# A change to a kernel

A Trainium2 kernel in raw Bass. Each change is traced through the code before it is run; then its result is given, and at the end why.

## The inputs

From the reference program:

~~~python
kernel_name = 'mk_conv_preact_d2_conv_nchw256_r4_9e6244'
_drawn_inputs = setup_inputs
def setup_inputs(seed: int=0):
    np.random.seed(seed)
    _w = jnp.asarray
    def _rec_inputs():
        import jax
        import jax.numpy as jnp
        _gk = jax.random.key(seed)
        x = -0.000125 + 0.9999 * jax.random.normal(jax.random.fold_in(_gk, 1), (2, 64, 64, 64), jnp.float32)
        return x
    x = _rec_inputs()
    def _L0_conv_setup():
        import jax, jax.numpy as jnp
        import numpy as np
        B, N, D = (2, 64, 64)
        key = jax.random.key(seed)
        ks = jax.random.split(key, 9)
        s = 1.0 / np.sqrt(D)
        return {'pair_repr': jax.random.normal(ks[0], (B, N, N, D), dtype=jnp.float32), 'Wa': jax.random.uniform(ks[1], (D, D), jnp.float32, -s, s), 'ba': jax.random.uniform(ks[2], (D,), jnp.float32, -s, s), 'Wb': jax.random.uniform(ks[3], (D, D), jnp.float32, -s, s), 'bb': jax.random.uniform(ks[4], (D,), jnp.float32, -s, s), 'Wg': jax.random.uniform(ks[5], (D, D), jnp.float32, -s, s), 'bg': jax.random.uniform(ks[6], (D,), jnp.float32, -s, s), 'Wo': jax.random.uniform(ks[7], (D, D), jnp.float32, -s, s), 'bo': jax.random.uniform(ks[8], (D,), jnp.float32, -s, s)}
    _L0_conv_all = _L0_conv_setup()
    _L0_conv_in = {k: v for k, v in _L0_conv_all.items() if k in ('Wa', 'ba', 'Wb', 'bb', 'Wg', 'bg', 'Wo', 'bo')}
    del _L0_conv_all
    def _L1_conv_setup():
        import jax, jax.numpy as jnp
        import numpy as np
        from jax import lax
        B, C, H, W = (8, 64, 32, 32)
        KS = 4
        key = jax.random.key(seed)
        x = jax.random.normal(key, (B, C, H, W), dtype=jnp.float32)
        k1 = jnp.array([1.0, 3.0, 3.0, 1.0], dtype=jnp.float32)
        k2 = jnp.outer(k1, k1)
        k2 = k2 / k2.sum() * 4.0
        filt = jnp.broadcast_to(k2[None, None, :, :], (C, 1, KS, KS)).astype(jnp.float32)
        return {'x': x, 'filt': filt}
    _L1_conv_all = _L1_conv_setup()
    _L1_conv_in = {k: v for k, v in _L1_conv_all.items() if k in ('filt',)}
    del _L1_conv_all
    return {'x': x, 'L0_conv_Wa': _L0_conv_in['Wa'], 'L0_conv_ba': _L0_conv_in['ba'], 'L0_conv_Wb': _L0_conv_in['Wb'], 'L0_conv_bb': _L0_conv_in['bb'], 'L0_conv_Wg': _L0_conv_in['Wg'], 'L0_conv_bg': _L0_conv_in['bg'], 'L0_conv_Wo': _L0_conv_in['Wo'], 'L0_conv_bo': _L0_conv_in['bo'], 'L1_conv_filt': _L1_conv_in['filt']}
def setup_inputs(seed=0):
    import zlib
    import numpy as np
    out = dict(_drawn_inputs(seed))
    spreads = {}
    factors = {}
    for name, (base, spread) in spreads.items():
        noise = np.random.default_rng([zlib.crc32(name.encode()), seed]).standard_normal(out[name].shape)
        drawn = base * np.exp(spread * noise) if base else spread * noise
        out[name] = jnp.asarray(drawn.astype(out[name].dtype))
    for name, factor in factors.items():
        out[name] = (out[name] * factor).astype(out[name].dtype)
    return out
~~~

## The kernel

This version passes the check below. Parts that the changes do not touch are left out, as marked.

~~~python
import numpy as np
import concourse.bass as bass
from concourse import mybir
from contextlib import ExitStack
WAVES = 4
ROWS = 8
CH = 4
TAPS = 16
def place():
    p = np.arange(128)
    return p // 8, p % 8
def mask_columns():
    p = np.arange(128)
    c, q = place()
    average = (c[:, None] // 2 == c[None, :] // 2) / 16.0
    above = (p[:, None] == p[None, :] + 1) & (q[None, :] != 7)
    bottom = average * (q == 7)[None, :]
    return [m.astype(np.float32) for m in (average, np.eye(128), above, bottom)]
def parameter_columns(Wa, ba, Wb, bb, Wg, bg, Wo, bo, filt):
# ... lines 20 to 23 left out
    rows = np.tile(np.concatenate([bb, bo])[None, :], (128, 1))
    channel = 16 * np.arange(WAVES)[None, :] + place()[0][:, None]
    taps = filt.reshape(64, TAPS)[channel].reshape(128, WAVES * TAPS)
    return [wa, wg, wb, wo, cols, rows, taps]
def preact_pair_mix_blur(nc, x, params, out):
# ... lines 29 to 31 left out
    B, C, H, D = x.shape
    UNITS = 2 * WAVES
    LAST = WAVES - 1
    EPS = 1e-5
# ... lines 36 to 38 left out
    with ctx:
        def sb(name, shape):
            return ctx.enter_context(nc.sbuf_tensor(name, shape, fp32))
        def pb(name, shape):
            return ctx.enter_context(nc.psum_tensor(name, shape, fp32))
        def sem(name):
            return ctx.enter_context(nc.semaphore(name))
        par = sb("par", [128, params.shape[1]])
        ends = np.cumsum([0, 128, 128, 128, 128, 64, 64, 64, 64, 2, 2 * D, WAVES * TAPS]).tolist()
        average, ident, above, bottom, W_A, W_G, W_B, W_O, bcol, brow, ftap = (
            par[:, a:b] for a, b in zip(ends, ends[1:]))
        IDENT, MASKS = ends[1:3]
        bb = brow[:, 0:D].rearrange("p (b n d) -> p b n d", b=1, n=1)
        bo = brow[:, D:2 * D].rearrange("p (n d) -> p n d", n=1)
# ... lines 53 to 62 stand in the diff
        rt = sb("rt", [128, WAVES, ROWS * 128])
        at = sb("at", [128, 2, 2, CH, D])
        bsb = sb("bsb", [128, 2, 2, CH, D])
        gate = sb("gate", [128, 2, 2, 256])
        zt = sb("zt", [128, WAVES, ROWS * 128])
        x1 = sb("x1", [128, WAVES, 2, ROWS + 1, D + 1])
        x1b = sb("x1b", [128, ROWS, D])
        y = sb("y", [128, WAVES, 2, ROWS, D])
        prod = sb("prod", [128, 2, 2, ROWS, D])
        part = sb("part", [128, 2, WAVES, 2, 6])
        mv = sb("mv", [128, 2, WAVES, 2, 2])
        minus = sb("minus", [128, 2, 2, WAVES, 2])
        nmu = minus[:, :, 0, :, :]
        dev = sb("dev", [128, 2, WAVES, 2])
        square = sb("square", [128, 2, WAVES, 2])
        veps = sb("veps", [128, 2, WAVES, 2])
        rstd = sb("rstd", [128, 2, WAVES, 2])
        coef = sb("coef", [128, WAVES, 2, 5])
        terms = sb("terms", [128, WAVES, 2, 5])
        beta = coef[:, :, :, 4]
# ... lines 83 to 89 stand in the diff
        ps_ab = pb("ps_ab", [128, 2, 512])
        ps_ot = pb("ps_ot", [128, 2, 512])
        ps_f = pb("ps_f", [128, 512])
        ps_s = pb("ps_s", [128, 512])
        last_acc = ps_ab[:, 1, :].rearrange("p (r d) -> p r d", d=D)
        MEANS, SQUARES, COPY = 0, 16, 24
        def below(w):
            return (ps_ot[:, 0, 0:2 * D] if w == LAST else ps_f[:, 0:2 * D]).rearrange("p (b d) -> p b d", b=2)
        ident_in, masks_in, params_in = sem("ident_in"), sem("masks_in"), sem("params_in")
        xs_in = [[sem(f"xs_in{w}_{b}") for b in range(2)] for w in range(WAVES)]
# ... lines 100 to 102 left out
        to_stat, stat_done, veps_ready = sem("to_stat"), sem("stat_done"), sem("veps_ready")
        images_done, centred, mu_ready = sem("images_done"), sem("centred"), sem("mu_ready")
        minus_ready = sem("minus_ready")
        rstd_done, gn_ready, xb_ready = sem("rstd_done"), sem("gn_ready"), sem("xb_ready")
        sums_ready, squares_ready = sem("sums_ready"), sem("squares_ready")
        t_done, rt_ready, rt0_ready = sem("t_done"), sem("rt_ready"), sem("rt0_ready")
# ... lines 109 to 115 left out
        pad_ready, halo_done, halo_ready = sem("pad_ready"), sem("halo_done"), sem("halo_ready")
        coef_ready, prod_ready = sem("coef_ready"), sem("prod_ready")
        base0_ready, base1_ready = sem("base0_ready"), sem("base1_ready")
        right_ready = sem("right_ready")
        add_done, y_dve = sem("add_done"), sem("y_dve")
        last_base, last_sum, last_shift = sem("last_base"), sem("last_sum"), sem("last_shift")
        block = ctx.enter_context(nc.Block())
        XJOBS = [range(0, 1), range(1, 2), range(2, 4)]
        X1JOB = len(XJOBS)
        def nth(job, step):
            return 2 * job + step + 1
        def given(job, step):
            return 2 * (job - 1 if job > 1 else job) + step + 1
        def job_of(tile, job):
            k, ws = (0, XJOBS[job]) if job < X1JOB else (1, range(job - X1JOB, job - X1JOB + 1))
            cols = tile[:, k, ws.start:ws.stop]
            return cols.rearrange("p w b -> p (w b)") if len(cols.shape) == 3 else cols.rearrange("p w b s -> p (w b) s")
        def both_of(job):
            k, ws = (0, XJOBS[job]) if job < X1JOB else (1, range(job - X1JOB, job - X1JOB + 1))
            return minus[:, k, :, ws.start:ws.stop, :].rearrange("p s w b -> p s (w b)")
        def columns(job):
            return 2 * len(XJOBS[job]) if job < X1JOB else 2
        def unit_of(wave, n):
            return wave.rearrange("p (r t n x) -> p n t r x", r=ROWS, t=2, n=2)[:, n]
        def by_row(half):
            return half.rearrange("p t (r x) -> p t r x", r=ROWS)
        def rows_of(wave, n):
            return wave.rearrange("p (i r q) -> p i r q", r=ROWS, q=8)[:, :, 4 * n:4 * n + 4, :]
        def by_image(bank):
            return bank.rearrange("p (r i q) -> p i r q", r=4, q=8)
        @block.sync
        def _(sp):
# ... lines 148 to 163 left out
            for w in range(LAST):
                for b in range(2):
                    sp.wait_ge(add_done, 2 * w + b + 1)
# ... lines 167 to 172 left out
        def _(pool):
            own_steps = [0]
            def link(ins):
                own_steps[0] += 1
                ins.then_inc(pool_step, 1)
                pool.wait_ge(pool_step, own_steps[0])
            def inverse_root(job):
                pool.wait_ge(veps_ready, job + 1)
                nc.gpsimd.tensor_tensor(job_of(rstd, job), job_of(veps, job), half[:, 0:columns(job)],
                                        ALU.pow).then_inc(rstd_done, 1)
            def filter_coefs(w):
                inverse_root(X1JOB + w)
                pool.wait_ge(rstd_done, X1JOB + w + 1)
                pool.wait_ge(nt_ready, w + 1)
                last = nc.gpsimd.tensor_tensor(
                    coef[:, w, :, :], terms[:, w, :, :],
                    rstd[:, 1, w, :].rearrange("p (b o) -> p b o", o=1).broadcast_to([128, 2, 5]), ALU.mult)
                if w < LAST:
                    link(last)
                    last = nc.gpsimd.tensor_scalar(coef[:, w, :, 0], coef[:, w, :, 0], 1.0, 1.0, ALU.add, ALU.mult)
                last.then_inc(coef_ready, 1)
            def filter_base(w):
                pool.wait_ge(coef_ready, w + 1)
                nc.gpsimd.tensor_scalar(y[:, w, 0, :, :], x1[:, w, 0, 0:ROWS, 0:D], coef[:, w, 0, 0:1], beta[:, w, 0:1],
                                        ALU.mult, ALU.add).then_inc(base0_ready, 1)
            def normalise(w):
                for b in range(2):
                    last = nc.gpsimd.tensor_scalar(gn[:, w, :, b, :], xs[:, w, b, :, :], nmu[:, 0, w, b:b + 1],
                                                   rstd[:, 0, w, b:b + 1], ALU.add, ALU.mult)
                last.then_inc(gn_ready, 1)
            def add_bo(w):
                for b in range(2):
                    pool.wait_ge(xs_in[w][b], 16)
                    nc.gpsimd.tensor_tensor(xb[:, w, b, :, :], xs[:, w, b, :, :],
                                            bo.broadcast_to([128, ROWS, D]), ALU.add).then_inc(xb_ready, 1)
            def add_product(w, b, k):
                n = 2 * w + b
                pool.wait_ge(prod_ready, 2 * n + k + 1)
                return nc.gpsimd.tensor_tensor(y[:, w, b, :, :], y[:, w, b, :, :], prod[:, n % 2, k, :, :], ALU.add)
            def add_products(w, b):
                pool.wait_ge(right_ready, 2 * w + b + 1)
                link(add_product(w, b, 0))
# ... lines 215 to 250 stand in the diff
        def _(act):
            act.wait_ge(half_set, 1)
            nc.scalar.activation(warm[:], half[:, 0:1], ACT.Sigmoid)
            def transposed_out(w, n):
                act.wait_ge(t_done, 2 * w + n + 1)
                nc.scalar.activation(rows_of(rt[:, w, :], n), by_image(ps_ot[:, n, :]), ACT.Copy).then_inc(rt_ready, 1)
            def a_out(g):
                act.wait_ge(a_done, g + 1)
                if g >= 2:
                    act.wait_ge(ab_done, g - 1)
                nc.scalar.activation(at[:, g % 2, :, :, :].rearrange("p b c j -> p b (c j)"), ps_ag[:, :, 0:256],
                                     ACT.Identity, bias=bcol[:, 0:1]).then_inc(at_ready, 1)
            def gate_out(g):
                act.wait_ge(g_done, g + 1)
                if g >= 2:
                    act.wait_ge(zt_ready, g - 1)
                nc.scalar.activation(gate[:, g % 2, :, :], ps_ag[:, :, 256:512], ACT.Sigmoid, bias=bcol[:, 1:2]).then_inc(gate_ready, 1)
            def halo_row(w):
# ... lines 269 to 275 stand in the diff
                                     ACT.Copy, scale=-1.0).then_inc(pad_ready, 1)
                nc.scalar.activation(terms[:, w, :, 4], nmu[:, 1, w, :], ACT.Copy,
                                     scale=tsum[:, w:w + 1]).then_inc(nt_ready, 1)
            def filter_base1(w):
                act.wait_ge(coef_ready, w + 1)
                if w >= 1:
                    act.wait_ge(right_ready, 2 * w)
                nc.scalar.activation(ps_f[:].rearrange("p (r d) -> p r d", d=D), x1[:, w, 1, 0:ROWS, 0:D], ACT.Identity,
                                     bias=beta[:, w, 1:2], scale=coef[:, w, 1, 0:1]).then_inc(base1_ready, 1)
            def filter_product(w, b, k):
                n = 2 * w + b
                act.wait_ge(coef_ready, w + 1)
                act.wait_ge(halo_ready, w + 1)
                if n >= 2:
                    act.wait_ge(add_done, n - 1)
                nc.scalar.activation(prod[:, n % 2, k, :, :], x1[:, w, b, 1:ROWS + 1, k:D + k], ACT.Copy,
                                     scale=coef[:, w, b, k + 2:k + 3]).then_inc(prod_ready, 1)
            for b in range(2):
                act.wait_ge(xs_in[1][b], 16)
                last = nc.scalar.activation(prod[:, 0, b, :, :], xs[:, 1, b, :, :], ACT.Copy, accum_out=sums[:, b:b + 1])
# ... lines 296 to 302 stand in the diff
            last.then_inc(squares_ready, 1)
            act.wait_ge(params_in, 16)
            for g in range(UNITS):
                w, n = divmod(g, 2)
                if n == 0:
                    a_out(g)
                    if g == 0:
                        for b in range(2):
                            last = nc.scalar.activation(terms[:, :, b, 0:4].rearrange("p w (a b) -> p w a b", b=2),
# ... lines 312 to 347 stand in the diff
            nc.scalar.activation(prod[:, 1, 1, :, :], x1[:, LAST, 0, 1:ROWS + 1, 0:D], ACT.Identity,
                                 bias=terms[:, LAST, 0, 4:5], scale=taps[:, LAST, 2:3]).then_inc(last_shift, 1)
            filter_product(LAST - 1, 1, 0)
            act.wait_ge(coef_ready, WAVES)
            nc.scalar.activation(x1b[:], x1[:, LAST, 1, 0:ROWS, 0:D], ACT.Identity,
                                 bias=beta[:, LAST, 1:2]).then_inc(last_base, 1)
        @block.vector
        def _(dve):
            steps = [0]
            def link(ins):
                steps[0] += 1
                ins.then_inc(dve_step, 1)
                dve.wait_ge(dve_step, steps[0])
# ... lines 361 to 363 left out
            def x1_part(w, b):
                dve.wait_ge(x1_ready, 2 * w + b + 1)
                ins = nc.vector.bn_stats(part[:, 1, w, b, :], x1[:, w, b, 0:ROWS, 0:D])
                if b == 1:
                    link(ins)
            def aggregate(job):
                for n in range(columns(job)):
                    last = nc.vector.bn_aggr(job_of(mv, job)[:, n, :], job_of(part, job)[:, n, :])
                last.then_inc(to_stat, 1)
            def deviation(job):
                n = columns(job)
                mean = ps_s[:, MEANS:MEANS + n]
                dve.wait_ge(stat_done, nth(job, 0))
                nc.vector.tensor_scalar(both_of(job), ps_s[:, MEANS:MEANS + 16].rearrange("p (s n) -> p s n", s=2)[:, :, 0:n],
                                        -1.0, None, ALU.mult).then_inc(minus_ready, 1)
                nc.vector.tensor_tensor(job_of(dev, job), job_of(mv, job)[:, :, 0], mean, ALU.subtract)
# ... lines 380 to 397 stand in the diff
                if job == 1:
                    nc.vector.tensor_scalar(job_of(veps, job), ps_s[:, SQUARES:SQUARES + n], 1.0 / (ROWS * D), EPS,
                                            ALU.mult, ALU.add).then_inc(veps_ready, 1)
                    return
                nc.vector.scalar_tensor_tensor(job_of(veps, job), ps_s[:, SQUARES:SQUARES + n], EPS, both_of(job)[:, 1, :],
                                               ALU.add, ALU.subtract).then_inc(veps_ready, 1)
            def b_out(g):
                dve.wait_ge(b_done, g + 1)
                if g >= 2:
                    dve.wait_ge(ab_done, g - 1)
                nc.vector.tensor_tensor(
                    bsb[:, g % 2, :, :, :],
                    ps_ab[:, :, 256:512].rearrange("p b (c l) -> p b c l", l=D),
                    bb.broadcast_to([128, 2, CH, D]), ALU.add).then_inc(bsb_ready, 1)
            def z_out(g):
                w, n = divmod(g, 2)
                dve.wait_ge(gate_ready, g + 1)
                dve.wait_ge(ab_done, g + 1)
                nc.vector.tensor_tensor(unit_of(zt[:, w, :], n), by_row(ps_ab[:, :, 0:256]), by_row(gate[:, g % 2, :, :]),
                                        ALU.mult).then_inc(zt_ready, 1)
            def x1_out(w, b):
# ... lines 419 to 421 left out
                nc.vector.tensor_tensor(x1[:, w, b, 0:ROWS, 0:D], ps_ot[:, b, :].rearrange("p (r d) -> p r d", d=D),
                                        xb[:, w, b, :, :], ALU.add).then_inc(x1_ready, 1)
            def filter_right(w, b):
                dve.wait_ge((base0_ready, base1_ready)[b], w + 1)
                dve.wait_ge(pad_ready, w + 1)
                base = (y[:, w, 0, :, :], ps_f[:].rearrange("p (r d) -> p r d", d=D))[b]
                nc.vector.scalar_tensor_tensor(y[:, w, b, :, :], x1[:, w, b, 0:ROWS, 1:D + 1], coef[:, w, b, 1:2], base,
                                               ALU.mult, ALU.add).then_inc(right_ready, 1)
            def filter_right_both(w):
                dve.wait_ge(base1_ready, w + 1)
                dve.wait_ge(halo_ready, w + 1)
                acc = ps_f[:].rearrange("p (r d) -> p r d", d=D)
                link(nc.vector.scalar_tensor_tensor(acc, x1[:, w, 1, 0:ROWS, 1:D + 1], coef[:, w, 1, 1:2], acc,
                                                    ALU.mult, ALU.add))
                nc.vector.scalar_tensor_tensor(y[:, w, 1, :, :], x1[:, w, 1, 1:ROWS + 1, 1:D + 1], coef[:, w, 1, 3:4], acc,
                                               ALU.mult, ALU.add).then_inc(right_ready, 1)
            def last_tap(k):
                row, col = k // 2, k % 2
                link(nc.vector.scalar_tensor_tensor(last_acc, x1[:, LAST, 0, row:ROWS + row, col:D + col],
                                                    taps[:, LAST, k:k + 1], last_acc, ALU.mult, ALU.add))
            nc.vector.memset(zeros[:], 0.0).then_inc(zeros_set, 1)
            for b in range(2):
# ... lines 444 to 477 stand in the diff
                    x_part(3, 0)
# ... lines 479 to 528 stand in the diff
            dve.wait_ge(last_shift, 1)
            link(nc.vector.tensor_tensor(last_acc, last_acc, prod[:, 1, 1, :, :], ALU.add))
            dve.wait_ge(rstd_done, job + 1)
            nc.vector.scalar_tensor_tensor(y[:, LAST, 0, :, :], last_acc, rstd[:, 1, LAST, 0:1], x1[:, LAST, 0, 0:ROWS, 0:D],
                                           ALU.mult, ALU.add).then_inc(y_dve, 1)
            dve.wait_ge(last_base, 2)
            dve.wait_ge(last_sum, 1)
            nc.vector.scalar_tensor_tensor(y[:, LAST, 1, :, :], ps_ag[:, 0, :].rearrange("p (r d) -> p r d", d=D),
                                           rstd[:, 1, LAST, 1:2], x1b[:], ALU.mult, ALU.add).then_inc(y_dve, 1)
        @block.tensor
        def _(pe):
            def idle_products(n, bank=ps_ab[:, 0, :]):
                for _ in range(n):
                    nc.tensor.matmul(bank[:, 0:128], zeros[:], zeros[:], start=True, stop=True)
            def stat_product(job, step):
                n = columns(job)
                if step == 0:
                    if job == 1:
                        pe.wait_ge(sums_ready, 1)
                    else:
                        pe.wait_ge(to_stat, given(job, 0))
                    if job >= 2:
                        pe.wait_ge(veps_ready, job)
                    if job == 1:
                        nc.tensor.matmul(ps_s[:, MEANS:MEANS + n], average, sums[:], start=True, stop=True).then_inc(stat_done, 1)
                    else:
                        nc.tensor.matmul(ps_s[:, MEANS:MEANS + 16].rearrange("p (s n) -> p s n", s=2)[:, :, 0:n], average,
                                         job_of(mv, job).rearrange("p n s -> p s n"), start=True,
                                         stop=True).then_inc(stat_done, 1)
                else:
                    if job == 1:
# ... lines 560 to 584 stand in the diff
            def raw_transposes(b, n):
                pe.wait_ge(xs_in[0][b], 16)
                for r in range(4):
                    last = nc.tensor.matmul(columns_of(n, r)[64 * b:64 * b + 64], xs[:, 0, b, 4 * n + r, :], by_t,
                                            start=True, stop=True, is_transpose=(b == 0))
                if b == 1:
                    last.then_inc(t_done, 1)
            def transposes(w, n):
                pe.wait_ge(gn_ready, w)
                if w >= 2:
                    pe.wait_ge(x1_ready, 2 * w - 3 + n)
                for r in range(4):
                    last = nc.tensor.matmul(columns_of(n, r), gn[:, w, 4 * n + r, :, :].rearrange("p b d -> p (b d)"), by_t,
                                            start=True, stop=True, is_transpose=True)
                last.then_inc(t_done, 1)
            def unit_images(g, b, t):
                w, n = divmod(g, 2)
                return rt[64 * b:64 * b + 64, w, 512 * n:512 * n + 512].rearrange(
                    "p (c t r q) -> p t c r q", c=CH, t=2, q=8)[:, t]
            def product_a(g):
                w = g // 2
                if w == 0:
                    pe.wait_ge(rt0_ready, g + 1)
# ... lines 608 to 611 left out
                for b in range(2):
                    for t in range(2):
                        last = nc.tensor.matmul(
                            ps_ag[64 * t:64 * t + 64, b, 0:256].rearrange("p (c j) -> p c j", c=CH),
                            W_A[64 * b:64 * b + 64, :],
                            unit_images(g, b, t).rearrange("p c r q -> p c (r q)"), start=True, stop=True)
                last.then_inc(a_done, 1)
            def product_b(g):
                if g >= 1:
                    pe.wait_ge(zt_ready, g)
                for c in range(CH):
                    for b in range(2):
                        for t in range(2):
                            last = nc.tensor.matmul(
# ... lines 626 to 628 left out
                last.then_inc(b_done, 1)
            def product_g(g):
                pe.wait_ge(at_ready, g + 1)
                for b in range(2):
                    for t in range(2):
                        m = 64 * (b ^ t)
                        last = nc.tensor.matmul(
                            ps_ag[m:m + 64, t, 256:512].rearrange("p (r c q) -> p c r q", r=ROWS, q=8),
                            W_G[64 * b:64 * b + 64, :], unit_images(g, b, t), start=True, stop=True)
                last.then_inc(g_done, 1)
            def product_ab(g):
                pe.wait_ge(at_ready, g + 1)
                pe.wait_ge(bsb_ready, g + 1)
                for c in range(CH):
                    for b in range(2):
                        for t in range(2):
                            m, k = 64 * (b ^ t), slice(64 * t, 64 * t + 64)
                            last = nc.tensor.matmul(
                                ps_ab[m:m + 64, t, 0:256].rearrange("p (r c q) -> p c r q", r=ROWS, q=8)[:, c],
                                bsb[k, g % 2, b, c, :],
                                at[k, g % 2, b, c, :].rearrange("p (r q) -> p r q", q=8), start=True, stop=True)
                last.then_inc(ab_done, 1)
            def product_o(w):
# ... lines 652 to 656 left out
                for r in range(ROWS):
                    for h in range(2):
                        for t in range(2):
                            last = nc.tensor.matmul(
                                ps_ot[64 * t:64 * t + 64, h ^ t, 64 * r:64 * r + 64],
                                zt[64 * h:64 * h + 64, w, 128 * r + 64 * t:128 * r + 64 * t + 64],
                                W_O[64 * h:64 * h + 64, :], start=True, stop=True)
                last.then_inc(o_done, 1)
            def halo(w):
                pe.wait_ge(x1_ready, 2 * w + 2)
                pe.wait_ge(to_stat, given(X1JOB + w, 0))
                if 1 <= w < LAST:
                    pe.wait_ge(right_ready, 2 * w)
                mean = mv[:, 1, w, :, 0].rearrange("p (b d) -> p b d", d=1).broadcast_to([128, 2, D])
                nc.tensor.matmul(below(w), above, x1[:, w, :, 0, 0:D], start=True, stop=False)
                nc.tensor.matmul(below(w), bottom, mean, start=False, stop=True).then_inc(halo_done, 1)
            def last_product(k):
                row, col = k // 2, k % 2
                return nc.tensor.matmul(ps_ag[:, 0, :].rearrange("p (r d) -> p r d", d=D), diag[:, k, :],
                                        x1[:, LAST, 1, row:ROWS + row, col:D + col], start=(k == 0), stop=(k == 3))
            pe.wait_ge(zeros_set, 1)
            idle_products(5)
            pe.wait_ge(ident_in, 16)
            raw_transposes(0, 0)
# ... lines 681 to 692 stand in the diff
                if g == 0:
                    product_a(g)
# ... lines 695 to 707 stand in the diff
                    product_b(g)
                    if g == 1:
                        transposes(w + 1, 0)
                        transposes(w + 1, 1)
                else:
                    transposes(w + 1, 0)
                    product_a(g)
# ... lines 715 to 726 stand in the diff
            pe.wait_ge(x1_ready, 2 * WAVES)
            last_product(0)
            stat_product(X1JOB + LAST, 0)
            halo(LAST)
            stat_product(X1JOB + LAST, 1)
            pe.wait_ge(pad_ready, WAVES)
            last_product(1)
            pe.wait_ge(halo_ready, WAVES)
            last_product(2)
            last_product(3).then_inc(last_sum, 1)
# ... lines 737 to 752 left out
~~~

## The check

Each version is built for the chip and then run in the instruction-level simulator with its race detector on. The run must end, and the outputs must be finite and agree with the reference within bounds. A version can fail by a data race, a semaphore race, a deadlock, NaN or inf, wrong values, a read of memory that it has not written, or a refusal by the build. The simulator fills memory that was never written with NaN and refuses most reads of bytes that still belong to an earlier tile. The race detector takes semaphore waits and drains, with what follows from them, as order. Queue order serves between TensorE's matmuls and transposes, except in the row-tile case below; on another engine it does not order a compute instruction's write after an earlier compute instruction's read, whatever the distance. It also counts as data races, when nothing orders them, two engines on one PSUM bank and 32-partition quadrant, reads included; two matmuls from different row tiles of one tiling mode into one bank and quadrant; and two Pool instructions in which different Q7 cores both read or both write the same 16 partitions, the cores being counted from each operand's start partition. A wait on an engine's compute instruction covers its earlier compute instructions. Most reads of SBUF or PSUM bytes last written under another tensor's name are refused, padding included.

## Change 1, to the kernel above

~~~diff
--- before.py
+++ after.py
@@ -53,10 +53,7 @@
         ftap = ftap.rearrange("p (w a b) -> p w a b", w=WAVES, a=4)
         xs = sb("xs", [128, WAVES, 2, ROWS, D])
         gn = sb("gn", [128, WAVES, ROWS, 2, D])
-        image_stats = sb("image_stats", [128, 32])
-        mu_image = image_stats[:, 0:16]
-        veps_image = sb("veps_image", [128, 16])
-        rstd_image = sb("rstd_image", [128, 16])
+        mu_image = sb("mu_image", [128, 16])
         sums = sb("sums", [128, 2])
         squares = sb("squares", [128, 2])
         xb = sb("xb", [128, WAVES, 2, ROWS, D])
@@ -83,7 +80,7 @@
         taps = terms[:, :, 0, 0:4]
         tsum = sb("tsum", [128, WAVES])
         diag = sb("diag", [128, 4, 128])
-        half = sb("half", [128, 16])
+        half = sb("half", [128, 4])
         warm = sb("warm", [128, 1])
         zeros = sb("zeros", [128, 128])
         ps_ag = pb("ps_ag", [128, 2, 512])
@@ -215,36 +212,37 @@
                 add_product(w, b, 1).then_inc(add_done, 1)
             nc.gpsimd.memset(half[:], -0.5).then_inc(half_set, 1)
             pool.wait_ge(half_set, 1)
-            pool.wait_ge(veps_ready, 1)
-            nc.gpsimd.tensor_tensor(rstd_image[:], veps_image[:], half[:], ALU.pow).then_inc(rstd_done, 1)
+            inverse_root(0)
             pool.wait_ge(params_in, 16)
             add_bo(0)
             inverse_root(1)
             pool.wait_ge(rstd_done, 2)
             normalise(1)
             add_bo(1)
+            inverse_root(2)
+            pool.wait_ge(rstd_done, 3)
+            normalise(2)
+            normalise(3)
             add_bo(2)
+            add_bo(3)
             pool.wait_ge(taps_ready, 1)
             for k in range(4):
                 last = nc.gpsimd.tensor_scalar(diag[:, k, :], ident, taps[:, LAST, k:k + 1], 0.0, ALU.mult, ALU.add)
             last.then_inc(diag_ready, 1)
-            inverse_root(2)
-            pool.wait_ge(rstd_done, 3)
-            normalise(2)
-            normalise(3)
-            add_bo(3)
             filter_coefs(0)
             filter_base(0)
             add_products(0, 0)
-            add_products(0, 1)
             filter_coefs(1)
             filter_base(1)
+            add_products(0, 1)
             add_products(1, 0)
-            add_products(1, 1)
+            pool.wait_ge(right_ready, 4)
+            link(add_product(1, 1, 0))
             filter_coefs(2)
             filter_base(2)
+            add_product(1, 1, 1).then_inc(add_done, 1)
+            add_products(2, 0)
             filter_coefs(LAST)
-            add_products(2, 0)
             pool.wait_ge(right_ready, 6)
             add_product(2, 1, 0).then_inc(add_done, 1)
         @block.scalar
@@ -269,7 +267,7 @@
                 act.wait_ge(halo_done, w + 1)
                 nc.scalar.activation(x1[:, w, :, ROWS, 0:D], below(w), ACT.Copy).then_inc(halo_ready, 1)
             def mean_column(w):
-                act.wait_ge(minus_ready, X1JOB + w)
+                act.wait_ge(minus_ready, X1JOB + w + 1)
                 act.wait_ge(tsum_ready, 1)
                 nc.scalar.activation(x1[:, w, :, :, D],
                                      nmu[:, 1, w, :].rearrange("p (b r) -> p b r", r=1).broadcast_to([128, 2, ROWS + 1]),
@@ -296,7 +294,7 @@
             last.then_inc(sums_ready, 1)
             act.wait_ge(stat_done, nth(1, 0))
             nc.scalar.activation(nmu[:, 0, 1, :], ps_s[:, MEANS:MEANS + 2], ACT.Copy, scale=-1.0 / (ROWS * D)).then_inc(minus_ready, 1)
-            act.wait_ge(minus_ready, 1)
+            act.wait_ge(minus_ready, 2)
             for b in range(2):
                 last = nc.scalar.activation(prod[:, 1, b, :, :], xs[:, 1, b, :, :], ACT.Square, bias=nmu[:, 0, 1, b:b + 1],
                                             accum_out=squares[:, b:b + 1])
@@ -312,36 +310,36 @@
                                                         ftap[:, :, 1:4:2, 1:4:2], ACT.Copy)
                         last.then_inc(taps_ready, 1)
                     if w >= 2:
+                        mean_column(w - 2)
                         halo_row(w - 2)
-                        mean_column(w - 2)
+                        filter_base1(w - 2)
+                        filter_product(w - 2, 0, 0)
                     gate_out(g)
                     if w >= 2:
-                        filter_product(w - 2, 0, 0)
+                        filter_product(w - 2, 0, 1)
                 else:
                     if 1 <= w < LAST:
                         transposed_out(w + 1, 0)
                     a_out(g)
                     if w >= 2:
-                        filter_product(w - 2, 0, 1)
+                        filter_product(w - 2, 1, 0)
                     if w == 0:
                         transposed_out(w + 1, 0)
                     if w < LAST:
                         transposed_out(w + 1, 1)
                     gate_out(g)
                     if w >= 2:
-                        filter_base1(w - 2)
-                        filter_product(w - 2, 1, 0)
                         filter_product(w - 2, 1, 1)
+            mean_column(LAST - 1)
             halo_row(LAST - 1)
-            mean_column(LAST - 1)
             act.wait_ge(x1_ready, 2 * LAST + 1)
             nc.scalar.activation(last_acc, x1[:, LAST, 0, 0:ROWS, 0:D], ACT.Copy,
                                  scale=taps[:, LAST, 0:1]).then_inc(last_base, 1)
+            filter_product(LAST - 1, 0, 0)
             mean_column(LAST)
-            filter_product(LAST - 1, 0, 0)
-            halo_row(LAST)
             filter_product(LAST - 1, 0, 1)
             filter_base1(LAST - 1)
+            halo_row(LAST)
             act.wait_ge(nt_ready, WAVES)
             act.wait_ge(halo_ready, WAVES)
             act.wait_ge(add_done, 2 * LAST - 2)
@@ -380,18 +378,17 @@
                 link(nc.vector.tensor_tensor(ps_s[:, COPY:COPY + n], job_of(mv, job)[:, :, 0], mean, ALU.subtract))
                 nc.vector.tensor_tensor(job_of(square, job), job_of(dev, job), ps_s[:, COPY:COPY + n],
                                         ALU.mult).then_inc(to_stat, 1)
+            def rows(u, n):
+                return rows_of(rt[:, 0, :], n)[:, 8 * u:8 * u + 8].rearrange("p i r q -> p r i q")
             def images(tile, u):
                 return tile[:, 8 * u:8 * u + 8].rearrange("p (r i q) -> p r i q", r=1, q=1).broadcast_to([128, 4, 8, 8])
             def centre(u, n):
                 dve.wait_ge(t_done, n + 1)
-                bank = by_image(ps_ot[:, n, :])[:, 8 * u:8 * u + 8].rearrange("p i r q -> p r i q")
-                nc.vector.tensor_tensor(bank, bank, images(mu_image, u), ALU.subtract).then_inc(centred, 1)
+                nc.vector.tensor_tensor(rows(u, n), by_image(ps_ot[:, n, :])[:, 8 * u:8 * u + 8].rearrange("p i r q -> p r i q"),
+                                        images(mu_image, u), ALU.subtract).then_inc(centred, 1)
             def scaled_out(u, n):
-                dve.wait_ge(centred, 4 if (u, n) == (1, 1) else 3)
-                return nc.vector.tensor_tensor(
-                    rows_of(rt[:, 0, :], n)[:, 8 * u:8 * u + 8].rearrange("p i r q -> p r i q"),
-                    by_image(ps_ot[:, n, :])[:, 8 * u:8 * u + 8].rearrange("p i r q -> p r i q"),
-                    images(rstd_image, u), ALU.mult)
+                dve.wait_ge(centred, 4)
+                return nc.vector.tensor_tensor(rows(u, n), rows(u, n), images(ps_f[:, 0:16], u), ALU.mult)
             def variance(job):
                 n = columns(job)
                 dve.wait_ge(stat_done, nth(job, 1))
@@ -444,34 +441,26 @@
                 last = x_part(0, b)
             link(last)
             aggregate(0)
-            dve.wait_ge(stat_done, nth(0, 0))
-            mean = ps_s[:, MEANS:MEANS + 2]
-            nc.vector.tensor_tensor(job_of(dev, 0), job_of(mv, 0)[:, :, 0], mean, ALU.subtract)
-            link(nc.vector.tensor_tensor(ps_s[:, COPY:COPY + 2], job_of(mv, 0)[:, :, 0], mean, ALU.subtract))
-            nc.vector.tensor_tensor(job_of(square, 0), job_of(dev, 0), ps_s[:, COPY:COPY + 2], ALU.mult).then_inc(to_stat, 1)
+            deviation(0)
             dve.wait_ge(images_done, 1)
-            nc.vector.tensor_copy(image_stats[:], ps_f[:, 16:48]).then_inc(mu_ready, 1)
+            nc.vector.tensor_copy(mu_image[:], ps_f[:, 16:32]).then_inc(mu_ready, 1)
             dve.wait_ge(mu_ready, 1)
             centre(0, 0)
-            dve.wait_ge(stat_done, nth(0, 1))
-            nc.vector.scalar_tensor_tensor(veps_image[:], ps_ag[:, 0, 0:16], EPS, image_stats[:, 16:32],
-                                           ALU.add, ALU.add).then_inc(veps_ready, 1)
+            variance(0)
             centre(0, 1)
             centre(1, 0)
-            dve.wait_ge(rstd_done, 1)
-            for n in range(2):
-                last = scaled_out(0, n)
-            last.then_inc(rt0_ready, 1)
             centre(1, 1)
-            for n in range(2):
-                last = scaled_out(1, n)
-            last.then_inc(rt0_ready, 1)
+            dve.wait_ge(images_done, 2)
+            for u in range(2):
+                for n in range(2):
+                    last = scaled_out(u, n)
+                last.then_inc(rt0_ready, 1)
             x_part(2, 0)
             for g in range(UNITS):
                 w, n = divmod(g, 2)
                 if g == 0:
+                    b_out(0)
                     variance(1)
-                    b_out(0)
                     x_part(2, 1)
                     z_out(0)
                 elif g == 1:
@@ -479,50 +468,51 @@
                     b_out(1)
                     link(x_part(3, 1))
                     aggregate(2)
+                    deviation(2)
+                    z_out(1)
+                    variance(2)
                     dve.wait_ge(params_in, 16)
                     nc.vector.tensor_reduce(tsum[:], ftap[:, :, 1:4:2, 1:4:2], mybir.AxisListType.XY,
                                             ALU.add).then_inc(tsum_ready, 1)
-                    z_out(1)
                 elif n == 0:
-                    job = 2 if g == 2 else X1JOB + w - 2
-                    deviation(job)
-                    variance(job)
                     b_out(g)
+                    if w >= 2:
+                        filter_right(w - 2, 0)
                     x1_out(w - 1, 0)
                     x1_out(w - 1, 1)
                     z_out(g)
-                    if w >= 2:
-                        filter_right(w - 2, 0)
+                    x1_part(w - 1, 0)
+                    if w == 1:
+                        x1_part(w - 1, 1)
+                        aggregate(X1JOB)
                 else:
-                    if w == 1:
-                        x1_part(w - 1, 0)
-                        x1_part(w - 1, 1)
                     b_out(g)
                     if w > 1:
-                        x1_part(w - 1, 0)
+                        x1_part(w - 1, 1)
+                        aggregate(X1JOB + w - 1)
+                    if w < LAST:
+                        deviation(X1JOB + w - 1)
+                    z_out(g)
                     if w == LAST:
-                        z_out(g)
-                    if w > 1:
-                        x1_part(w - 1, 1)
-                    aggregate(X1JOB + w - 1)
-                    if w < LAST:
-                        z_out(g)
-                    if w >= 2:
+                        filter_right(w - 2, 1)
+                        deviation(X1JOB + w - 1)
+                    else:
+                        variance(X1JOB + w - 1)
+                    if w == 2:
                         filter_right(w - 2, 1)
             job = X1JOB + LAST
             x1_out(LAST, 0)
-            deviation(job - 1)
             x1_out(LAST, 1)
             variance(job - 1)
             x1_part(LAST, 0)
             x1_part(LAST, 1)
             aggregate(job)
+            filter_right(LAST - 1, 0)
             deviation(job)
             dve.wait_ge(last_base, 1)
             dve.wait_ge(pad_ready, WAVES)
             last_tap(1)
             variance(job)
-            filter_right(LAST - 1, 0)
             dve.wait_ge(halo_ready, WAVES)
             last_tap(3)
             filter_right_both(LAST - 1)
@@ -560,25 +550,15 @@
                         pe.wait_ge(squares_ready, 1)
                     else:
                         pe.wait_ge(to_stat, given(job, 1))
-                        pe.wait_ge(minus_ready, job)
+                        pe.wait_ge(minus_ready, job + 1)
                     nc.tensor.matmul(ps_s[:, SQUARES:SQUARES + n], average, squares[:] if job == 1 else job_of(square, job),
                                      start=True, stop=True).then_inc(stat_done, 1)
-            def image_product(out, column):
+            def image_product(at, column):
                 for b in range(2):
                     last = nc.tensor.matmul(
-                        out[64 * b:64 * b + 64], column[:, b:b + 1].broadcast_to([128, D]),
+                        ps_f[64 * b:64 * b + 64, at:at + 16], column[:, b:b + 1].broadcast_to([128, D]),
                         average.rearrange("p (t u c q) -> p u c t q", t=2, u=2, q=8)[:, :, :, :, 0], start=True, stop=True)
-                return last
-            def image_statistics(step):
-                pe.wait_ge(to_stat, step + 1)
-                if step == 0:
-                    nc.tensor.matmul(ps_s[:, MEANS:MEANS + 2], average, job_of(mv, 0)[:, :, 0], start=True,
-                                     stop=True).then_inc(stat_done, 1)
-                    for s in range(2):
-                        last = image_product(ps_f[:, 16 + 16 * s:32 + 16 * s], mv[:, 0, 0, :, s])
-                    last.then_inc(images_done, 1)
-                else:
-                    image_product(ps_ag[:, 0, 0:16], square[:, 0, 0, :]).then_inc(stat_done, 1)
+                last.then_inc(images_done, 1)
             def columns_of(n, r):
                 return ps_ot[:, n, 128 * r:128 * r + 128].rearrange("p (x t q) -> p t x q", t=2, q=8)
             by_t = ident.rearrange("p (t x q) -> p t x q", t=2, q=8)
@@ -681,12 +661,16 @@
             raw_transposes(0, 1)
             raw_transposes(1, 0)
             pe.wait_ge(masks_in, 16)
-            image_statistics(0)
+            stat_product(0, 0)
+            image_product(16, mv[:, 0, 0, :, 0])
             raw_transposes(1, 1)
-            image_statistics(1)
+            stat_product(0, 1)
+            stat_product(1, 0)
+            idle_products(1)
             pe.wait_ge(mu_ready, 1)
-            stat_product(1, 0)
-            idle_products(5)
+            pe.wait_ge(rstd_done, 1)
+            image_product(0, rstd[:, 0, 0, :])
+            idle_products(3)
             pe.wait_ge(params_in, 16)
             for g in range(UNITS):
                 w, n = divmod(g, 2)
@@ -695,13 +679,14 @@
                     product_b(g)
                     stat_product(1, 1)
                 elif n == 0:
-                    job = 2 if g == 2 else X1JOB + w - 2
                     product_a(g)
-                    stat_product(job, 0)
-                    if w >= 2:
-                        halo(w - 2)
+                    if w == 2:
+                        halo(0)
+                    elif w == LAST:
+                        stat_product(X1JOB + 1, 1)
                     product_b(g)
-                    stat_product(job, 1)
+                    if w == LAST:
+                        halo(1)
                     product_o(w - 1)
                 elif g == 1 or w == LAST:
                     product_a(g)
@@ -715,12 +700,21 @@
                     product_b(g)
                     transposes(w + 1, 1)
                 product_g(g)
+                if g == 1:
+                    stat_product(2, 0)
+                elif g == 3:
+                    stat_product(X1JOB, 0)
                 product_ab(g)
-            idle_products(2, ps_ot[:, 0, :])
+                if g == 1:
+                    stat_product(2, 1)
+                elif g == 3:
+                    stat_product(X1JOB, 1)
+                elif n == 1:
+                    stat_product(X1JOB + w - 1, 0)
+            idle_products(1, ps_ot[:, 0, :])
             product_o(LAST)
-            stat_product(X1JOB + LAST - 1, 0)
+            stat_product(X1JOB + LAST - 1, 1)
             halo(LAST - 1)
-            stat_product(X1JOB + LAST - 1, 1)
             idle_products(4)
             pe.wait_ge(diag_ready, 1)
             pe.wait_ge(gate_ready, UNITS)
~~~

### Trace

**Step 1. The hunks in order.**
- SBUF: `image_stats`, `veps_image` and `rstd_image` go, and `mu_image` becomes its own tensor. `half` shrinks from 16 columns to 4.
- Pool: `inverse_root(0)` replaces the image power. `add_bo`, `normalise`, `filter_coefs` and `add_products` are reordered, touching `rstd`, `gn`, `xb`, `y`, `rstd_done` and `add_done`.
- ACT: the `minus_ready` thresholds rise by one, and the filter jobs for `ps_f`, `prod` and `x1` are reordered.
- DVE definitions: `centre` writes `rt` instead of `ps_ot`; `scaled_out` works in place on `rt` with `ps_f[:, 0:16]`.
- DVE body: `deviation(0)` and `variance(0)` replace inline code; `scaled_out` waits `images_done` 2; per-unit jobs are reordered.
- PE definitions: `image_statistics` goes, `image_product` writes `ps_f`, and `minus_ready` waits become `job + 1`.
- PE body: `stat_product(0, 0)`, `(0, 1)`, `(1, 0)` run at the start, the last now before `pe.wait_ge(mu_ready, 1)`; later `stat_product` and `halo` calls move.

**Step 2. Is `half` wide enough, and do removed names linger?**
`columns(job)` gives 2, 2, 4 for jobs 0, 1, 2 and 2 from job 3 on, so `half[:, 0:columns(job)]` never passes 4. No printed line after the change uses `veps_image`, `rstd_image` or `image_stats`. This closes.

**Step 3. Do the new `minus_ready` counts agree?**
`deviation(0)` now increments to 1, the ACT copy for job 1 to 2, `deviation(2)` to 3, and `deviation(3 + w)` to 4 + w. `mean_column(w)` waits `X1JOB + w + 1`, which is 4 for w=0 and 7 for w=3. ACT's own wait is 2.
Could increments from DVE and ACT arrive out of order? ACT's copy follows `act.wait_ge(stat_done, nth(1, 0))`, which is 3. Count 2 of `stat_done` comes from `stat_product(0, 1)`, which waits `minus_ready` 1 first. The order is fixed.

**Step 4. Do the `to_stat` counts agree?**
`given(0, 0)` is 1 and `given(0, 1)` is 2; `aggregate(0)` and the square in `deviation(0)` supply them. Job 1 uses `sums_ready` and `squares_ready`. `given(2, 0)` is 3, from `aggregate(2)`, and `given(3, 0)` is 5, from `aggregate(3)`. All come from DVE in its program order.

**Step 5. Is the new wave-0 scaling right in value?**
`image_product(16, mv[:, 0, 0, :, 0])` writes `ps_f[:, 16:32]`, and DVE copies it to `mu_image` after `images_done` 1. `centre` writes `rt` as [128, 4, 8, 8] from `ps_ot` minus the broadcast mean, incrementing `centred` to 4 over the four calls.
`image_product(0, rstd[:, 0, 0, :])` averages `rstd`, which is constant over the 16 partitions of a channel pair; 16 terms of 1/16 return it. `scaled_out` takes one SBUF and one PSUM input, which is legal on the Vector engine. `dve.wait_ge(centred, 4)` covers its in-place reads.
`variance(0)` forms square + EPS − minus, where `minus` holds the negated mean of the variances, so the sum has the correct sign.

**Step 6. Are the `ps_f` accesses ordered?**
PE's second write to `ps_f` follows `pe.wait_ge(mu_ready, 1)`, which the DVE copy out of `ps_f[:, 16:32]` increments. It also follows `rstd_done` 1. DVE reads columns 0:16 only after `images_done` 2. The next user, `halo(0)`, waits `x1_ready` 2, which lies after `scaled_out` on DVE. `ps_f` is closed.

**Step 7. Are the `ps_s` accesses ordered for jobs 0 and 1?**
This bank is now used for job 0's squares as well; the old version put them in `ps_ag[:, 0, 0:16]`.
- PE: `stat_product(0, 0)` writes `ps_s[:, 0:16]` sliced to two columns per half; `stat_done` becomes 1.
- DVE: `deviation(0)` waits 1, reads the means, writes `ps_s[:, 24:26]`, reads it in the square, and increments `to_stat` to 2.
- PE: `stat_product(0, 1)` waits `to_stat` 2 and `minus_ready` 1, then writes `ps_s[:, 16:18]`; `stat_done` becomes 2. DVE's earlier accesses are covered by that wait.
- DVE: `variance(0)` waits `stat_done` 2 and reads `ps_s[:, 16:18]`, then increments `veps_ready` to 1.
- PE: `stat_product(1, 0)` comes directly after `stat_product(0, 1)`. For job 1 it executes only `pe.wait_ge(sums_ready, 1)`, since `if job >= 2:` skips the `veps_ready` wait. It then writes `ps_s[:, 0:2]` on all 128 partitions.

Does anything place DVE's read of 16:18 before that matmul?

**Step 8. Looking for a path.**
`sums_ready` comes from ACT after `act.wait_ge(xs_in[1][b], 16)` and the two accumulating copies; ACT's only earlier printed wait is `half_set`, from Pool. Nothing there follows `variance(0)`. The PE waits passed so far are `zeros_set`, `ident_in`, `xs_in`, `masks_in`, `to_stat` 2 and `minus_ready` 1; all DVE increments among them precede `variance(0)`.
The waits that could help come later: `pe.wait_ge(mu_ready, 1)` and `pe.wait_ge(rstd_done, 1)`, the second of which does follow `veps_ready` 1, stand after `stat_product(1, 0)` and `idle_products(1)`.
In DVE's order, `variance(0)` even comes after the `mu_image` copy and `centre(0, 0)`, so PE is likely to arrive first.

The columns differ, but the Trainium skill's PSUM page says a TensorE write and a VectorE read in one bank and 32-partition quadrant collide even at disjoint columns, and must be guarded by bank and quadrant. `ps_s` is one 512-word bank and both accesses cover every quadrant. The access pair is unordered.

**Step 9. A second pair from the same cause.**
After `stat_done` 3, ACT reads `ps_s[:, MEANS:MEANS + 2]` for job 1. That read is not ordered against `variance(0)` either, and the check counts reads of two engines on one bank.

**Step 10. Remaining order, for a hang.**
ACT's `mean_column(0)` at g=4 needs `minus_ready` 4, from `deviation(3)` at DVE's g=3. Pool's `filter_coefs(0)` needs `veps_ready` 4, from `variance(3)` at g=3, and `nt_ready` 1, from that `mean_column`. `filter_right(0, 0)` at g=4 then gets `base0_ready`.
`filter_coefs(2)` on Pool needs `veps_ready` 6, from `variance(5)` in DVE's tail, whose earlier instructions need nothing from Pool's later work. ACT's `filter_product(2, 0, 0)` waits `add_done` 3, supplied by `add_products(1, 0)`, which precedes it on Pool. No cycle appears on these printed lines.

**Step 11. Weighing.**
Counts, operands and values hold up where traced. The fault met first, early in the run and with no ordering on any schedule, is the matmul of `stat_product(1, 0)` into the `ps_s` bank beside DVE's `variance(0)` read. The forecast is that the race detector reports a PSUM bank conflict on `ps_s`.

Verdict before the run: it fails with a data race (chance of passing: 5 in 100).

### Result

The version failed with a data race.

~~~text
PsumBankConflict: PSUM bank conflict (core 0): DVE READ(ps_s) and the earlier PE WRITE(ps_s) both use PSUM bank 7, partitions 0-31, and nothing orders them: the earlier instruction is PE instruction #26 and engine DVE is only synchronized with PE instructions through #25.
Prior Instruction I-599 :  PE Matmult wait:S[sums_ready]>=1 out=[dt.float32@ps_s_set:[[512, 128], [1, 2]]] in=[dt.float32@sums_set:[[2, 128], [1, 2]], dt.float32@par_set:[[962, 128], [1, 128]]] start_tensor_calc=True stop_tensor_calc=True tile_size=(128, 128) tile_position=(0, 0)  update:S[stat_done]++1
Current Instruction I-359 : DVE TensorScalarPtr wait:S[stat_done]>=2 out=[dt.float32@veps_set:[[16, 128], [1, 2]]] in=[dt.float32@ps_s_set+16:[[512, 128], [1, 2]], 0.00001, dt.float32@minus_set+8:[[32, 128], [1, 2]]] op0=AluOpType.add reverse0=False op1=AluOpType.subtract reverse1=False apply_transpose=False is_tensor_scalar_addr=False is_scalar_tensor_tensor=True is_tensor_tensor_scan=False negate_second_output=False  update:S[veps_ready]++1
~~~

## Trying a fix

Steps 7 and 8 found this: PE #26 is `stat_product(1, 0)`, DVE I-359 `variance(0)`, both on `ps_s`, bank 7. Job 1 needs `veps_ready` 1. Separately, moving `mean_column` before `halo_row` and `filter_base1` before `filter_product` leaves `halo_row`'s read of `ps_f` unordered before `filter_base1`'s write; `halo_ready` supplies it.

~~~diff
--- before.py
+++ after.py
@@ -277,4 +277,5 @@
             def filter_base1(w):
                 act.wait_ge(coef_ready, w + 1)
+                act.wait_ge(halo_ready, w + 1)
                 if w >= 1:
                     act.wait_ge(right_ready, 2 * w)
@@ -538,5 +539,5 @@
                     else:
                         pe.wait_ge(to_stat, given(job, 0))
-                    if job >= 2:
+                    if job >= 1:
                         pe.wait_ge(veps_ready, job)
                     if job == 1:
~~~

`variance(0)` needs only work PE issued before `stat_product(1, 0)`, so the new wait ends; ACT's step 9 read follows through `stat_done` 3. Each `halo_row(w)` precedes `filter_base1(w)` on ACT, so `halo_ready` `w + 1` cannot block on later ACT work. No count changes. The remaining risk is a hidden race among the reordered filter jobs or in left-out lines; the traced counts and waits otherwise agree, which favours a pass. Chance of passing: 84 in 100.

The patched version passed the check.

The run confirms that the version with both edits ends with agreeing outputs and no reported race; it was not run on a chip. The `veps_ready` wait cures the reported fault and keeps the new job order, but gives up the overlap of job 1's mean product with `variance(0)`. The `halo_ready` wait had no run alone, so its need rests on the code; for `w` 2, `filter_product(2, 0, 0)` already waits for it. No other printed place shows a need to mend.

## Why change 1 failed

The deciding rule stands in the check and in the Trainium skill's PSUM page: one bank and quadrant, whatever the columns. Before the change, job 0's squares lay in `ps_ag[:, 0, 0:16]`, so DVE's last job 0 access to `ps_s` came before `to_stat` 2, for which PE waited in `image_statistics(1)`. That page reports wrong reads and error 1004 when accesses overlap, so a run on a chip can go wrong too.

The trace in hindsight. Steps 7 and 8 decided it. Step 9's second pair is real on the code, though no run reported it; in the patched version it is gone, because `stat_done` 3 then follows `veps_ready` 1.

Step 6 is false in "`ps_f` is closed". It stops at `halo(0)`. ACT's `halo_row(0)` then reads `ps_f`, and the moved `filter_base1(0)` writes it on ACT with only `coef_ready` 1 between. That traces back to `mean_column(0)`, issued before `halo_row(0)`, so the write after read is unordered by the check's rule. The same holds at `w` 1, where `right_ready` 2 does not follow `halo_row(1)` either. No run reported this pair, since both waits were added in one patch.

Step 10's finding of no hang is borne out for the patched version, which ran to its end.

To carry over. When a product is moved ahead of a wait, or results move into a shared PSUM bank, list every other engine's read or write of that bank in the same quadrants, at any column, and name the wait that orders it before or after the matmul. When jobs of one engine other than TensorE are reordered, also check that each write still waits, directly or through other waits, for that engine's own earlier read of the same bytes.
